# A change to a kernel

A Trainium2 kernel in Tile. Each change is traced through the code before it is run; then its result is given, and at the end why.

## The reference

~~~python
import numpy as np
import jax
import jax.numpy as jnp
def _softmax(x, axis=-1):
    return jax.nn.softmax(x, axis=axis)
def _gelu(x):
    return jax.nn.gelu(x, approximate=True)
def _silu(x):
    return jax.nn.silu(x)
def _sigmoid(x):
    return jax.nn.sigmoid(x)
def _layernorm(x, axis=-1, eps=1e-5):
    m = jnp.mean(x, axis=axis, keepdims=True)
    v = jnp.var(x, axis=axis, keepdims=True)
    return (x - m) / jnp.sqrt(v + eps)
def _scatter_add(tgt, idx, src, axis=0):
    return tgt.at[idx].add(src)
def _segment_sum(src, seg, n):
    return jax.ops.segment_sum(src, seg, n)
kernel_name = 'mk_conv_preact_d2_conv_nchw256_f8a961'
def setup_inputs(seed: int = 0):
    np.random.seed(seed)
    _w = jnp.asarray
    def _rec_inputs():
        import jax
        import jax.numpy as jnp
        _gk = jax.random.key(seed)
        x = -0.0002928 + 1 * jax.random.normal(jax.random.fold_in(_gk, 1), (4, 256, 64, 64), jnp.float32)
        return x
    x = _rec_inputs()
    def _L0_conv_setup():
        import jax, jax.numpy as jnp
        import numpy as np
        from jax import lax
        NUM_HEADS = 8
        HEAD_DIM = 32
        DIM = NUM_HEADS * HEAD_DIM
        SR = 2
        B, H, W = (4, 64, 64)
        key = jax.random.key(seed)
        ks = jax.random.split(key, 6)
        x = jax.random.normal(ks[0], (B, DIM, H, W), dtype=jnp.float32)
        Wq = jax.random.normal(ks[1], (DIM, DIM), dtype=jnp.float32) * (1.0 / np.sqrt(DIM))
        Wk = jax.random.normal(ks[2], (DIM, DIM, SR, SR), dtype=jnp.float32) * (1.0 / np.sqrt(DIM * SR * SR))
        Wv = jax.random.normal(ks[3], (DIM, DIM, SR, SR), dtype=jnp.float32) * (1.0 / np.sqrt(DIM * SR * SR))
        rel_h = jax.random.normal(ks[4], (1, NUM_HEADS, HEAD_DIM, 1, H // SR), dtype=jnp.float32)
        rel_w = jax.random.normal(ks[5], (1, NUM_HEADS, HEAD_DIM, W // SR, 1), dtype=jnp.float32)
        return {'x': x, 'Wq': Wq, 'Wk': Wk, 'Wv': Wv, 'rel_h': rel_h, 'rel_w': rel_w}
    _L0_conv_all = _L0_conv_setup()
    _L0_conv_in = {k: v for k, v in _L0_conv_all.items() if k in ('Wq', 'Wk', 'Wv', 'rel_h', 'rel_w', )}
    del _L0_conv_all
    def _L1_conv_setup():
        import jax, jax.numpy as jnp
        import numpy as np
        from jax import lax
        DIM = 256
        NUM_HEADS = 8
        AREA = 4
        HEAD_DIM = DIM // NUM_HEADS
        def _conv1x1(x, w, b):
            return jnp.einsum('bchw,oc->bohw', x, w) + b[None, :, None, None]
        def _dwconv7(x, w, b):
            y = lax.conv_general_dilated(x, w, window_strides=(1, 1), padding=[(3, 3), (3, 3)], dimension_numbers=('NCHW', 'OIHW', 'NCHW'), feature_group_count=x.shape[1])
            return y + b[None, :, None, None]
        key = jax.random.key(seed)
        ks = jax.random.split(key, 7)
        B, C, H, W = (4, DIM, 64, 64)
        x = jax.random.normal(ks[0], (B, C, H, W), dtype=jnp.float32)
        s = 0.02
        w_qkv = jax.random.normal(ks[1], (3 * C, C), dtype=jnp.float32) * s
        b_qkv = jnp.zeros((3 * C,), dtype=jnp.float32)
        w_pe = jax.random.normal(ks[2], (C, 1, 7, 7), dtype=jnp.float32) * s
        b_pe = jnp.zeros((C,), dtype=jnp.float32)
        w_proj = jax.random.normal(ks[3], (C, C), dtype=jnp.float32) * s
        b_proj = jnp.zeros((C,), dtype=jnp.float32)
        return {'x': x, 'w_qkv': w_qkv, 'b_qkv': b_qkv, 'w_pe': w_pe, 'b_pe': b_pe, 'w_proj': w_proj, 'b_proj': b_proj}
    _L1_conv_all = _L1_conv_setup()
    _L1_conv_in = {k: v for k, v in _L1_conv_all.items() if k in ('w_qkv', 'b_qkv', 'w_pe', 'b_pe', 'w_proj', 'b_proj', )}
    del _L1_conv_all
    return {
        "x": x,
        "L0_conv_Wq": _L0_conv_in["Wq"],
        "L0_conv_Wk": _L0_conv_in["Wk"],
        "L0_conv_Wv": _L0_conv_in["Wv"],
        "L0_conv_rel_h": _L0_conv_in["rel_h"],
        "L0_conv_rel_w": _L0_conv_in["rel_w"],
        "L1_conv_w_qkv": _L1_conv_in["w_qkv"],
        "L1_conv_b_qkv": _L1_conv_in["b_qkv"],
        "L1_conv_w_pe": _L1_conv_in["w_pe"],
        "L1_conv_b_pe": _L1_conv_in["b_pe"],
        "L1_conv_w_proj": _L1_conv_in["w_proj"],
        "L1_conv_b_proj": _L1_conv_in["b_proj"],
    }
def reference(x, L0_conv_Wq, L0_conv_Wk, L0_conv_Wv, L0_conv_rel_h, L0_conv_rel_w, L1_conv_w_qkv, L1_conv_b_qkv, L1_conv_w_pe, L1_conv_b_pe, L1_conv_w_proj, L1_conv_b_proj):
    import jax
    import jax.numpy as jnp
    def _L0_conv_ref(x, Wq, Wk, Wv, rel_h, rel_w):
        import jax, jax.numpy as jnp
        import numpy as np
        from jax import lax
        NUM_HEADS = 8
        HEAD_DIM = 32
        DIM = NUM_HEADS * HEAD_DIM
        SR = 2
        B, H, W = (4, 64, 64)
        b, c, h, w = x.shape
        nh, hd = (NUM_HEADS, HEAD_DIM)
        scale = hd ** (-0.5)
        dn = ('NCHW', 'OIHW', 'NCHW')
        q = jnp.einsum('oc,bchw->bohw', Wq, x).reshape(b, nh, hd, h * w)
        k = lax.conv_general_dilated(x, Wk, window_strides=(SR, SR), padding='VALID', dimension_numbers=dn).reshape(b, nh, hd, -1)
        v = lax.conv_general_dilated(x, Wv, window_strides=(SR, SR), padding='VALID', dimension_numbers=dn).reshape(b, nh, hd, -1)
        attn = jnp.einsum('bhdn,bhdm->bhnm', q, k)
        pos = (rel_h + rel_w).reshape(nh, hd, -1)
        attn = attn + jnp.einsum('bhdn,hdm->bhnm', q, pos)
        attn = jax.nn.softmax(attn * scale, axis=-1)
        out = jnp.einsum('bhdm,bhnm->bhdn', v, attn).reshape(b, c, h, w)
        return out
    def _L1_conv_ref(x, w_qkv, b_qkv, w_pe, b_pe, w_proj, b_proj):
        import jax, jax.numpy as jnp
        import numpy as np
        from jax import lax
        DIM = 256
        NUM_HEADS = 8
        AREA = 4
        HEAD_DIM = DIM // NUM_HEADS
        def _conv1x1(x, w, b):
            return jnp.einsum('bchw,oc->bohw', x, w) + b[None, :, None, None]
        def _dwconv7(x, w, b):
            y = lax.conv_general_dilated(x, w, window_strides=(1, 1), padding=[(3, 3), (3, 3)], dimension_numbers=('NCHW', 'OIHW', 'NCHW'), feature_group_count=x.shape[1])
            return y + b[None, :, None, None]
        B, C, H, W = x.shape
        N = H * W
        nh, hd, area = (NUM_HEADS, HEAD_DIM, AREA)
        Na = N // area
        Ba = B * area
        qkv = _conv1x1(x, w_qkv, b_qkv)
        qkv = qkv.reshape(B, 3 * C, N).transpose(0, 2, 1)
        qkv = qkv.reshape(Ba, Na, nh, 3, hd)
        q = qkv[:, :, :, 0, :]
        k = qkv[:, :, :, 1, :]
        v = qkv[:, :, :, 2, :]
        scale = jnp.asarray(hd, x.dtype) ** (-0.5)
        attn = jnp.einsum('bihd,bjhd->bhij', q, k) * scale
        attn = jax.nn.softmax(attn, axis=-1)
        out = jnp.einsum('bhij,bjhd->bihd', attn, v)
        out = out.reshape(B, N, C)
        v_full = v.reshape(B, N, C)
        out = out.reshape(B, H, W, C).transpose(0, 3, 1, 2)
        v_full = v_full.reshape(B, H, W, C).transpose(0, 3, 1, 2)
        out = out + _dwconv7(v_full, w_pe, b_pe)
        return _conv1x1(out, w_proj, b_proj)
    def _gn(v, G=32, eps=1e-5):
        B_, C_, H_, W_ = v.shape
        g = v.reshape(B_, G, C_ // G, H_, W_)
        m = jnp.mean(g, axis=(2, 3, 4), keepdims=True)
        s = jnp.var(g, axis=(2, 3, 4), keepdims=True)
        return ((g - m) / jnp.sqrt(s + eps)).reshape(v.shape)
    def _ln_c(v, eps=1e-6):
        m = jnp.mean(v, axis=1, keepdims=True)
        s = jnp.var(v, axis=1, keepdims=True)
        return (v - m) / jnp.sqrt(s + eps)
    def _ln_t(v, eps=1e-5):
        m = jnp.mean(v, axis=-1, keepdims=True)
        s = jnp.var(v, axis=-1, keepdims=True)
        return (v - m) / jnp.sqrt(s + eps)
    def _to_tokens(v):
        B_, C_, H_, W_ = v.shape
        return v.reshape(B_, C_, H_ * W_).transpose(0, 2, 1)
    def _from_tokens(t, like):
        B_, C_, H_, W_ = like.shape
        return t.transpose(0, 2, 1).reshape(B_, C_, H_, W_)
    x = x + _L0_conv_ref(_gn(x), L0_conv_Wq, L0_conv_Wk, L0_conv_Wv, L0_conv_rel_h, L0_conv_rel_w)
    x = x + _L1_conv_ref(_gn(x), L1_conv_w_qkv, L1_conv_b_qkv, L1_conv_w_pe, L1_conv_b_pe, L1_conv_w_proj, L1_conv_b_proj)
    return x
~~~

## The kernel

This version passes the check below. Parts that the changes do not touch are left out, as marked.

~~~python
from collections import deque
from contextlib import ExitStack
import concourse.bass as bass
import concourse.tile as tile
from concourse import mybir
from concourse.masks import make_identity
from concourse._compat import with_exitstack
FP = mybir.dt.float32
I32 = mybir.dt.int32
AF = mybir.ActivationFunctionType
ALU = mybir.AluOpType
AX = mybir.AxisListType
P = 128
B, C, HH, WW = 4, 256, 64, 64
N = HH * WW
# ... lines 16 to 18 left out
TA = N // NAREA
RA = HH // NAREA
MK = 1024
NKT = MK // P
CH = 512
NCH = N // CH
# ... lines 25 to 30 left out
TY, TX, NY, XT, NP, TC = 16, 2, 4, WW // 2 + 4, 88, 8
# ... lines 32 to 38 left out
BLOCKS = [("A", b) for b in range(B)] + [("B", b) for b in range(B)]
UNITS = 2 * NCH
PHASES = -(-2 * len(BLOCKS) * UNITS * NKT // 3)
# ... lines 42 to 59 left out
):
# ... lines 61 to 129 left out
    turn = [0]
    def ps_pair(name):
        turn[0] += 1
        return ps_banks(turn[0] % 3, name)
    def ps_side(name):
        if now[0] < 0:
            return ps_pair(name)[:, 0, :]
        return psum.tile([P, CH], FP, tag="side", name=name, bufs=1)
    plan = {}
    def at(g, j, f):
        g, j = g + int(j // NKT), int(j % NKT)
# ... lines 141 to 151 stand in the diff
        next(side[0][1], None)
        if side[0][0] == 0:
# ... lines 154 to 163 stand in the diff
        else:
            quick.append(f)
    stats, norms = {}, {}
    def stats_of(key):
        if key not in stats:
            stats[key] = pool.tile([P, CT, NCH, 6], FP, tag="st", name=f"st_{key[0]}{key[1]}", bufs=2)
        return stats[key]
    def plan_norm(key, g, j):
        name = f"{key[0]}{key[1]}"
        made = {}
        def aggregate():
# ... lines 175 to 178 left out
            for t in range(CT):
                V.bn_aggr(out=mv[:, t, :], in_=stats[key][:, t].rearrange("p c s -> p (c s)"))
# ... lines 181 to 188 left out
        def variances():
# ... lines 190 to 192 left out
            norm = pool.tile([P, 2, CT], FP, tag="norm", name=f"norm_{name}", bufs=8)
            shift, rstd = norm[:, 0, :], norm[:, 1, :]
# ... lines 195 to 197 left out
            norms[key] = shift, rstd
# ... lines 199 to 201 left out
    def normalize(key, dst, src, t, by_vector=False):
        while key not in norms:
            while begun():
                advance()
            quick.popleft()()
        shift, rstd = norms[key]
# ... lines 208 to 213 left out
    def k_tile(key):
        return pool.tile([P, 2, MK], FP, tag="k", name="k_" + "_".join(map(str, key)), bufs=2)
    def v_tile(key):
        return pool.tile([P, NKT, C], FP, tag="v", name="v_" + "_".join(map(str, key)), bufs=2)
# ... lines 218 to 231 left out
    def score_product(out, s, h, cols):
        g, j = divmod(s, NKT)
        rows, unit = slice(HD * h, HD * h + HD), units[g]
# ... lines 235 to 237 left out
    def scores(f):
# ... lines 239 to 246 left out
        if half is not None:
# ... lines 248 to 254 left out
        if half is not None:
# ... lines 256 to 259 left out
        def exp_full(n):
            g, j = divmod(full, NKT)
# ... lines 262 to 267 left out
        def exp_half():
            if half is None:
                return
            (g, j), u = divmod(half[0], NKT), half[1]
# ... lines 272 to 278 left out
    def weighted(s, av, u=None):
        g, j = divmod(s, NKT)
        unit, v = units[g], units[g][3]()
        for h in range(4):
            if u is None:
# ... lines 284 to 287 left out
            T.matmul(
                out, lhsT=v[:, j, unit[0] * P + HD * h : unit[0] * P + HD * h + HD], rhs=rhs,
                start=(j == 0 and not u), stop=(j == NKT - 1), skip_group_check=True,
            )
    def add_up(s, n):
        g = s // NKT
# ... lines 294 to 296 left out
    def divisors(g, *extra):
        dens[g] = ps_side("den") if g < len(units) - 1 else ps_pair("den")[:, 0, :]
        acc = accs.pop(g)
        sets = [lambda h: acc[:, 2 * (h % 2) + h // 2, :]] + [lambda h: made_p[s, h % 2][:, h // 2, :] for s in extra]
        for n, p in enumerate(sets):
# ... lines 302 to 306 left out
    def divide(g, unit):
        if g == len(units) - 1:
            rb = pool.tile([P, CH], FP, tag="p", name="rb", bufs=PB)
            V.reciprocal(rb, dens[g])
            V.tensor_mul(unit[4]()[:, unit[0], :], avs.pop(g), rb)
            spare.extend((dens.pop(g), rb))
# ... lines 313 to 316 left out
        S.copy(den_sb, dens.pop(g))
        G.dma_start(rows, den_sb[0:P:HD, :])
        G.dma_start(few[:, 0, :], rows.rearrange("h (q n) -> (h q) n", n=CH // HD))
        made = {}
        def reciprocals():
            rb = made["rb"] = pool.tile([P, CH], FP, tag="rb", name="rb", bufs=1)
            recs = dram.tile([4, CH], FP, tag="recs", name=f"recs_{g}", bufs=4)
            V.reciprocal(few[:, 1, :], few[:, 0, :])
            V.tensor_reduce(sums[:, :, g], few, AX.X, ALU.add)
            G.dma_start(recs.rearrange("h (q n) -> (h q) n", n=CH // HD), few[:, 1, :])
            for h in range(4):
                G.dma_start(rb[HD * h : HD * h + HD, :], recs[h : h + 1, :].to_broadcast([HD, CH]))
# ... lines 329 to 335 stand in the diff
        return atts[key]
    def plan_a(b, u, prep):
        key = ("A", b)
        early = prep - (5 if b else 0)
        areas = {}
        seen = {}
        def look(c):
            seen[c] = first[c] if b == 0 else load_chunk(b, c, "xs")
        def add_stats(c):
            for t in range(CT):
                V.bn_stats(out=stats_of(key)[:, t, c, :], in_=seen[c][:, t, :])
        taps = {}
        def load(a):
            areas[a] = [first[2 * a + half] if b == 0 else load_chunk(b, 2 * a + half, "xa") for half in range(2)]
        def make_taps(a, n):
            t, i, half = n // 4, n // 2 % 2, n % 2
            if n == 0:
                h = pool.tile([P, CT, TA], FP, tag="h", name=f"taps_{b}_{a}", bufs=3)
                taps[a] = h.rearrange("p t (u w n) -> p t u w n", u=2, w=2)
            normalize(
                key,
                taps[a][:, t, i, :, P * half : P * half + P].rearrange("p w (i j) -> p w i j", j=32),
                areas[a][half].rearrange("p t (i u j w) -> p t u w i j", u=2, w=2, j=32)[:, t, i], t,
                b == 0 and a == 0 and half == 1,
            )
            if n == 7:
                areas.pop(a)
# ... lines 363 to 368 stand in the diff
                product(
                    ps, lhsT=wk0_sb[:, t, 2 * i + w, qd * P : (qd + 1) * P], rhs=taps[a][:, t, i, w],
                    start=(n == 0), stop=(n == 7),
                )
                if n % 2 and n < 7:
                    yield
            S.copy(k[:, qd, a * 256 : (a + 1) * 256], ps)
            if a == NAREA - 1:
                rows = k[:, qd, :].rearrange("p (i j) -> p i j", j=32)
                V.tensor_add(rows, rows, relh_sb[:, qd : qd + 1, :].to_broadcast([P, 32, 32]))
                V.tensor_add(rows, rows, relw_sb[:, qd, :].unsqueeze(2).to_broadcast([P, 32, 32]))
                if qd == 1:
                    ks[key] = k
# ... lines 382 to 387 stand in the diff
                product(
                    ps, lhsT=taps[a][:, t, i, w, m * P : (m + 1) * P], rhs=wv0_sb[:, t, 2 * i + w, :],
                    start=(n == 0), stop=(n == 7),
                )
                if n % 2 and n < 7:
                    yield
            S.copy(v[:, 2 * a + m, :], ps)
            if a == NAREA - 1 and m == 1:
                vs[key] = v
        for c in range(NCH):
            at(early + c // 2, 4 * (c % 2), lambda c=c: look(c))
            at(early + c // 2, 4 * (c % 2) + 3, lambda c=c: add_stats(c))
        plan_norm(key, early + 4 if b != 1 else 0, 1)
        for a in range(NAREA):
# ... lines 402 to 408 stand in the diff
        xcs, hqs, made_q = {}, {}, {}
        def fetch(c):
            hqs[c] = load_chunk(b, c, "hq")
# ... lines 412 to 417 stand in the diff
            for t in range(CT):
                product(
                    ps, lhsT=wq0_sb[:, t, qd * P : (qd + 1) * P], rhs=hq[:, t, :], start=(t == 0), stop=(t == CT - 1)
                )
                if t == 0:
                    yield
            S.copy(made_q[c][:, qd, :], ps)
            if qd == 1:
                qs["A", b, c] = made_q.pop(c)
                hqs.pop(c)
        def load_residual(c):
            xcs[c] = load_chunk(b, c, "xc")
        def add_residual(c):
            V.tensor_add(xcs[c], xcs[c], atts["A", b, c])
        def store_chunk(c):
            xc = xcs.pop(c)
            for t in range(CT):
                V.bn_stats(out=stats_of(("B", b))[:, t, c, :], in_=xc[:, t, :])
            nc.sync.dma_start(xmid[b][c], xc)
        for c in range(NCH):
# ... lines 438 to 444 stand in the diff
            at(g + 4, 2, lambda c=c: store_chunk(c))
        return [
            (
                n % 2,
                lambda n=n: need(qs, ("A", b, n // 2))[:, n % 2, :],
                lambda: need(ks, key),
                lambda: need(vs, key),
                lambda n=n: att_of(("A", b, n // 2)),
            )
            for n in range(UNITS)
        ]
    def plan_b(b, u):
        key = ("B", b)
        hs = {}
        def load(a):
            hs[a] = pool.tile([P, CT, TA], FP, tag="h", name=f"h1_{b}_{a}", bufs=3)
            for half in range(2):
                nc.sync.dma_start(hs[a][:, :, half * CH : (half + 1) * CH], xmid[b][2 * a + half])
        def norm(a, t):
# ... lines 464 to 469 stand in the diff
            for t in range(CT):
                product(
                    ps, lhsT=wqkv_sb[:, t, 1, qd * P : (qd + 1) * P],
                    rhs=hs[a][:, t, half * CH : (half + 1) * CH], start=(t == 0), stop=(t == CT - 1),
                )
                if t == 0:
                    yield
            S.activation(
                k[:, qd, :].rearrange("p (r f t x) -> p t r f x", r=4, f=TX, t=4)[:, 2 * half : 2 * half + 2],
                ps.rearrange("p (t r x f) -> p t r f x", t=2, r=4, f=TX), AF.Identity, bias=bqkv_sb[:, 1, qd : qd + 1],
            )
            if qd == 1 and half == 1:
                ks["B", b, a] = k
        def load_v(a, n):
            vcs[a, n] = pool.tile([P, 2, 4 * TX, XT], FP, tag="vc", name=f"vc_{b}_{a}_{n}", bufs=4)
            nc.sync.dma_start(vcs[a, n], vala[b][a][:, :, 2 * n : 2 * n + 2].rearrange("t c h f x -> (t c) h f x"))
        def make_v(a, n):
            if n == 0:
                kvs["v"] = v_tile(("B", b, a))
            v, vc = kvs["v"], vcs.pop((a, n))
            V.transpose(
                out=v[:, :, 2 * n * HD : 2 * (n + 1) * HD].rearrange("p j (h x) -> p h j x", h=2),
                in_=vc[:, :, :, 1 : 1 + WW // TX],
            )
# ... lines 494 to 499 stand in the diff
            for t in range(CT):
                product(
                    ps, lhsT=wqkv_sb[:, t, 0, qd * P : (qd + 1) * P],
                    rhs=hs[c // 2][:, t, (c % 2) * CH : (c % 2 + 1) * CH],
                    start=(t == 0), stop=(t == CT - 1),
                )
                if t == 0:
                    yield
            S.activation(q[:, qd, :], ps, AF.Identity, bias=bqkv_sb[:, 0, qd : qd + 1])
            if qd == 1:
                qs["B", b, c] = q
        for a in range(NAREA):
# ... lines 512 to 518 stand in the diff
                at(g - 3, 1 + 2 * n, lambda a=a, n=n: load_v(a, n))
                at(g - 2, 1 + 2 * n, lambda a=a, n=n: make_v(a, n))
        for c in range(NCH):
            at(u + 2 * c - 2, 4, lambda c=c: soon_tasks([(2, make_q, c, qd) for qd in range(2)]))
        rest, made_x = {}, {}
        def load_residual(c):
# ... lines 525 to 530 stand in the diff
            for y in range(c * RC, (c + 1) * RC):
                n, r = y // TY, TY - 1 - y % TY
                nc.sync.dma_start(
                    cv[:, t, :].rearrange("p (f r x) -> p r f x", f=TX, r=RC)[:, y - c * RC],
                    conv[b][t * P : (t + 1) * P, r * TX : (r + 1) * TX, n, :],
                )
        def by_column(a):
            return a.rearrange("p (f q) -> p q f", f=TX)
        def add_conv(c, ts=range(CT)):
            cv, att = rest[c], atts["B", b, c]
            for t in ts:
                V.scalar_tensor_tensor(
# ... lines 543 to 545 left out
        def project(c, to):
# ... lines 547 to 556 left out
            if to == 1:
                rest.pop(c)
                nc.sync.dma_start(ov[b][:, :, c * CH : (c + 1) * CH], made_x.pop(c))
        def project_last(c):
            cv, xm, ps = rest[c], made_x[c], [ps_pair("ops")[:, 0, :] for _ in range(CT)]
            for t in range(CT):
                if t == CT - 1:
                    divide(len(units) - 1, units[-1])
                    add_conv(c, [t])
                    for n in range(2):
                        V.tensor_reduce(sums[:, n, len(units) - 1 :], spare[n], AX.X, ALU.add)
# ... lines 568 to 572 left out
            within = pool.tile([P, 2 * len(units)], FP, tag="p", name="within", bufs=PB)
# ... lines 574 to 598 left out
        return [
            (
                n % 2,
                lambda n=n: need(qs, ("B", b, n // 2))[:, n % 2, :],
                lambda n=n: need(ks, ("B", b, n // 4)),
                lambda n=n: need(vs, ("B", b, n // 4)),
# ... lines 605 to 608 left out
    def plan_zeros(g):
# ... lines 610 to 621 left out
        def taps():
# ... lines 623 to 630 left out
        def matrices(k, dcs):
            if k not in made:
                made[k] = pool.tile([NP, 2, TY, TX * TC], FP, tag="band", name=f"made_{k}", bufs=2)
            band = made[k]
            for dc in dcs:
                p = NP // 2 * (dc // 2 % 2) + dc % 2
                nc.sync.dma_start(
                    band[p : p + 2 * (TY + 6) - 1 : 2, dc // 4],
                    bass.AP(
                        tensor=bands.tensor, offset=bands.offset + (k * BY * BX + TX + 5 - dc) * TC,
                        ap=[[BX * TC, TY + 6], [BX * TC, TY], [1, TX * TC]],
                    ),
                )
            if TX + 5 in dcs:
                nc.sync.dma_start(mats[k], made.pop(k))
        at(g, 0, zeros)
        at(g, 4, taps)
# ... lines 648 to 654 stand in the diff
            made["h"] = chunk_tile(f"hv_{b}_{c}")
            nc.sync.dma_start(made["h"], xmid[b][c])
        def norm(t):
# ... lines 658 to 665 stand in the diff
                product(
                    ps, lhsT=wqkv_sb[:, tt, 2, t * P : (t + 1) * P], rhs=h[:, tt, :],
                    start=(tt == 0), stop=(tt == CT - 1),
                )
                if tt == 0:
                    yield
            S.activation(
                vout[:, :, :, 1 : 1 + WW // TX], ps.rearrange("p (r x f) -> p r f x", r=RC, f=TX), AF.Identity,
                bias=bqkv_sb[:, 2, t : t + 1],
            )
            for n in range(2):
                nc.sync.dma_start(
                    vala[b][c // 2][2 * (c % 2) + n, :, 4 * t : 4 * t + 4].rearrange("c h f x -> h c (f x)"),
                    vout[:, 4 * n : 4 * n + 4].rearrange("p r f x -> p (r f x)"),
                )
            out = vout.rearrange("p r f x -> p r (f x)")
            for f in range(TX):
                at_row = (1 - f) * (XT - 1)
                nc.sync.dma_start(
                    vals[b][HALO + c * RC : HALO + (c + 1) * RC, f, t * P : (t + 1) * P, :].rearrange("r p x -> p r x"),
                    out[:, :, at_row : at_row + XT],
                )
            if t == CT - 1:
                stored[b, c] = True
# ... lines 690 to 698 stand in the diff
        if not shares:
            return
        b, k = shares[0]
        for c in range(NCH):
            if must:
                need(stored, (b, c))
            elif (b, c) not in stored:
                return
        shares.popleft()
        row, size = C * XT, TC * XT
        if b and (b * (C // TC) + k) % 3 == 2:
            place = const.tile([P, 2 * CT * 4 * C], FP, tag="wkv", name=f"share_{b}_{k}")
            n = 2 * NY * size
            xs = place[:NP, :n].rearrange("p (h y c x) -> p h y c x", h=2, y=NY, c=TC)
            band = place[:NP, n : n + 2 * TY * TX * TC].rearrange("p (h y m) -> p h y m", h=2, y=TY)
# ... lines 714 to 720 stand in the diff
            nc.sync.dma_start(
                xs[p : p + NP // 2, a // 2].rearrange("p y c x -> p y (c x)")[:, :, : size - 3],
                bass.AP(
                    tensor=vals[b].tensor, offset=vals[b].offset + k * size + a,
                    ap=[[row, NP // 2], [TY * TX * row, NY], [1, size - 3]],
                ),
            )
    def convolve(b, n):
# ... lines 729 to 735 stand in the diff
                        T.matmul(
                            ps[HD * m : HD * m + HD, (2 * k + i) * size : (2 * k + i + 1) * size].rearrange(
                                "p (y x) -> p y x", y=NY
                            ),
                            lhsT=band[:, half].rearrange("p y (x c) -> p (y x) c", c=TC)[:, :, 4 * i + m],
                            rhs=xs[:, half, :, 4 * i + m, : WW // TX], start=(half == 0), stop=(half == 1),
                        )
            if k == 0:
                load_share(False)
                yield
        out = pool.tile([P, 4, size], FP, tag="cout", name=f"cout_{b}_{n}", bufs=2)
        S.copy(out.rearrange("p i y -> p (i y)"), ps)
        nc.sync.dma_start(
# ... lines 749 to 761 stand in the diff
        if layer == "A":
            units += plan_a(b, u, u - UNITS)
            plan_norm(("B", b), u + UNITS + 2, 3)
        else:
            units += plan_b(b, u)
# ... lines 767 to 775 stand in the diff
    for g, j in sorted(k for k in plan if k[0] < 0):
        do(g, j)
        while side:
            advance()
    engines = mybir.EngineType
    ctx.enter_context(
        tc.manual_schedule(engines={engines.PE, engines.Activation, engines.DVE, engines.Pool, engines.SP})
    )
    final = len(units) - 1
    av_of, weights_left, sums_left, opened = {}, {}, {}, set()
    to_add, to_divide = deque(), deque()
    def accumulate(s, u):
        g = s // NKT
        if g not in weights_left:
            av_of[g] = psum.tile([P, CH], FP, tag="av", name="av", bufs=1)
            weights_left[g] = 2 * NKT
        weighted(s, av_of[g], u)
        weights_left[g] -= 2 if u is None else 1
        if weights_left[g] <= 2 * (NKT - 1):
            opened.add(g)
    def evict(g):
        if weights_left[g] == 0 and g in av_of:
            avs[g] = pool.tile([P, CH], FP, tag="av", name="av_sb", bufs=2)
            S.copy(avs[g], av_of.pop(g))
    def add_ready():
        for _ in range(len(to_add)):
            s, n = to_add.popleft()
            g = s // NKT
            if s % NKT and g not in opened:
                to_add.append((s, n))
                continue
            if s % NKT and s != last - 1:
                add_up(s, n)
            sums_left[g] = sums_left.get(g, 2 * NKT) - 1
# ... lines 810 to 816 stand in the diff
        return done
    def boundary(parts):
# ... lines 819 to 826 stand in the diff
            full, half = parts_of(f)
            mine = sorted(([half] if half else []) + [(full, None)], key=lambda b: b[0])
        due = bool(to_divide)
        exps[0]()
        add_ready()
        due = bool(to_divide) if f >= PHASES else due
        exps[1]()
        cut = boundary(before)
        for s, u in before[:cut]:
            accumulate(s, u)
# ... lines 837 to 843 stand in the diff
            if g < final:
                divide(g, units[g])
            waiting = 0
        elif cut or waiting > 4 or due or f >= PHASES:
            side_parts(4 if waiting > 8 else 2)
        elif boundary(mine):
            side_parts(1 if begun() else 2 if waiting >= 4 else 0)
        else:
            side_parts(1)
        for s, u in before[cut:]:
            accumulate(s, u)
        add_ready()
        if f >= PHASES:
            side_parts(2)
        if before:
            evict(before[-1][0] // NKT)
        if quick and not begun():
            quick.popleft()()
# ... lines 862 to 867 stand in the diff
class PairUnit:
    def __init__(self, group, qd, s):
        self.group, self.qd, self.s = group, qd, s
@with_exitstack
def general_path(
    ctx: ExitStack,
    tc: tile.TileContext,
    x: bass.AP,
    wq0: bass.AP,
    wk0: bass.AP,
    wv0: bass.AP,
# ... lines 879 to 887 left out
):
# ... lines 889 to 895 left out
    def load_x(b):
        tiles = []
        for a in range(NAREA):
            xt = pool.tile([P, CT, TA], FP, tag="x", name=f"x_{a}", bufs=5)
            nc.sync.dma_start(xt, xv[bass.ds(b, 1)].rearrange("o p t n -> p (o t) n")[:, :, a * TA : (a + 1) * TA])
            tiles.append(xt)
# ... lines 902 to 998 left out
    def v_tile(name):
        v = pool.tile([P, NKT, NH // 2, 3, HD], FP, tag="v", name=name, bufs=2)
        for kt in range(NKT):
# ... lines 1002 to 1005 left out
    def spread_heads(tiles, cols, ps, bias):
        for i in range(4):
            dst = tiles[i % 2][64 * (i // 2) : 64 * (i // 2) + 32, cols]
            rows = slice(32 * i, 32 * i + 32)
            if bias is None:
# ... lines 1011 to 1057 left out
    def weighted(u, av, kt, p):
        for i in range(2):
            T.matmul(
                av[64 * i : 64 * i + 64, :], lhsT=u.v[:, kt, 2 * u.qd + i, u.s : u.s + 2, :],
                rhs=p[:, i, :], start=(kt == 0), stop=(kt == NKT - 1),
# ... lines 1063 to 1071 left out
    def attend(groups, side):
        units = [PairUnit(g, g % 2, s) for g in range(len(groups)) for s in range(2)]
# ... lines 1074 to 1076 left out
        open_unit(units[0])
        for n in range(8):
            max_item(units[0], n)
        max_join(units[0])
        max_rows(units[0])
        for ui, u in enumerate(units):
            nx = units[ui + 1] if ui + 1 < len(units) else None
            u.v, u.att = u.v_of(), u.att_of()
            av = psum.tile([P, CH], FP, tag="av", name="av", bufs=1)
            todo = side.get(ui, [])
            done = 0
            before = None
            for j in range(NKT):
                p = probs(u, j)
                if nx is not None:
# ... lines 1092 to 1099 left out
                if before is not None:
                    weighted(u, av, j - 1, before)
                before = p
                upto = (len(todo) * (j + 1)) // NKT
                for f in todo[done:upto]:
                    f()
                done = upto
            weighted(u, av, NKT - 1, before)
# ... lines 1108 to 1110 left out
    def layer0(b, xs):
        st = stats_tile(f"st0")
        for a in range(NAREA):
            for half in range(2):
                add_stats(st, xs[a], a, half)
# ... lines 1116 to 1118 left out
        for a in range(NAREA):
            h = pool.tile([P, CT, RP * WW], FP, tag="h", name=f"h_0kv_{a}", bufs=2)
            taps = h[:, :, :TA].rearrange("p t (u w n) -> p t u w n", u=2, w=2)
            pixels = xs[a].rearrange("p t (i u j w) -> p t u w i j", u=2, w=2, j=32)
            for t in range(CT):
                for u in range(2):
                    V.tensor_scalar(
                        taps[:, t, u].rearrange("p w (i j) -> p w i j", j=32), pixels[:, t, u],
                        mean[:, t : t + 1], rstd[:, t : t + 1], ALU.subtract, ALU.mult,
                    )
            for qd in range(2):
                ps = ps_any(f"k0ps_{a}_{qd}", True)[:, :256]
                for n in range(8):
                    t, u, w = n // 4, n // 2 % 2, n % 2
                    T.matmul(
                        ps, lhsT=wk0_sb[:, t, 2 * u + w, qd * P : (qd + 1) * P],
                        rhs=taps[:, t, u, w], start=(n == 0), stop=(n == 7),
# ... lines 1136 to 1146 left out
            for m in range(2):
                ps = ps_any(f"v0ps_{a}_{m}", True)[:, :C]
                for n in range(8):
                    t, u, w = n // 4, n // 2 % 2, n % 2
                    T.matmul(
                        ps, lhsT=taps[:, t, u, w, m * P : (m + 1) * P],
# ... lines 1153 to 1156 left out
        hs, qs, atts = {}, {}, {}
        def make_h(a):
            hs[a] = normed(xs, mean, rstd, a * RA, (a + 1) * RA, f"0_{a}")
        def make_q(g, wide=False):
            c, qd = g // 2, g % 2
            qs[g] = pair_tiles("q", CH, 4, f"q0_{g}")
            project_heads(
                qs[g], slice(0, CH), wq0_sb[:, :, qd * P : (qd + 1) * P], hs[c // 2],
# ... lines 1165 to 1170 left out
        def add_residual(c):
            a, half = c // 2, c % 2
            xc = xs[a][:, :, half * CH : (half + 1) * CH]
            G.tensor_tensor(xc, xc, atts[c], ALU.add)
        def finish(c):
            add_stats(st1, xs[c // 2], c // 2, c % 2)
# ... lines 1177 to 1180 left out
        side = {u: [] for u in range(2 * ngroups)}
        for a in range(1, NAREA):
            side[8 * a - 4].append(lambda a=a: make_h(a))
        for g in range(1, ngroups):
            side[2 * g - 2].append(lambda g=g: make_q(g))
        for c in range(7):
            side[4 * c + 4].append(lambda c=c: add_residual(c))
            side[4 * c + 5].append(lambda c=c: finish(c))
        make_h(0)
        make_q(0, True)
        attend(groups, side)
# ... lines 1192 to 1194 left out
    def layer1(b, xs, st):
        mean, rstd = group_stats(st, f"1")
        hs, qs, ks, vs, atts, pads, accs = {}, {}, {}, {}, {}, {}, {}
        def rows_of(a):
            return max(0, a * RA - HALO), min(HH, (a + 1) * RA + HALO)
        def make_h(a):
            hs[a] = normed(xs, mean, rstd, *rows_of(a), f"1_{a}")
# ... lines 1202 to 1204 left out
        def make_q(g, wide=False):
            a, half, qd = g // 4, g // 2 % 2, g % 2
            qs[g] = pair_tiles("q", CH, 4, f"q1_{g}")
            project_heads(
                qs[g], slice(0, CH), wqkv_sb[:, :, 0, qd * P : (qd + 1) * P], hs[a],
                own(a, half * CH, CH), bqkv_sb[:, 0, qd : qd + 1], f"q1ps_{g}", wide,
            )
        def make_k(a, qd, half, wide=False):
            if half == 0:
                ks[a, qd] = k_tiles(f"k1_{a}_{qd}")
            project_heads(
                ks[a, qd], slice(half * CH, (half + 1) * CH), wqkv_sb[:, :, 1, qd * P : (qd + 1) * P],
                hs[a], own(a, half * CH, CH), bqkv_sb[:, 1, qd : qd + 1],
                f"k1ps_{a}_{qd}_{half}", wide,
            )
        def make_v(a, m, wide=False):
# ... lines 1221 to 1223 left out
            for n in range(2):
                for t in range(CT):
                    T.matmul(
                        ps[:, n * C : (n + 1) * C], lhsT=hs[a][:, t, own(a, (2 * m + n) * P, P)],
# ... lines 1228 to 1234 left out
        def make_pad(a, t):
# ... lines 1236 to 1239 left out
            for lo in range(r0, r1, 8):
# ... lines 1241 to 1243 left out
                for tt in range(CT):
                    T.matmul(
                        ps[:, :n], lhsT=wqkv_sb[:, tt, 2, t * P : (t + 1) * P],
                        rhs=hs[a][:, tt, (lo - r0) * WW : (hi - r0) * WW],
# ... lines 1248 to 1275 left out
        def finish(a, half):
# ... lines 1277 to 1281 left out
            for to in range(CT):
# ... lines 1283 to 1288 left out
                V.scalar_tensor_tensor(
                    o[:, to, :], ps, bproj_sb[:, to : to + 1], xs[a][:, to, cols], ALU.add, ALU.add
# ... lines 1291 to 1301 left out
        side = {u: [] for u in range(2 * ngroups)}
        for a in range(NAREA):
            u0 = 8 * a
            if a > 0:
                side[u0 - 4].append(lambda a=a: make_h(a))
                for half in range(2):
                    side[u0 - 3].append(lambda a=a, half=half: make_k(a, 0, half))
                for m in range(4):
                    side[u0 - 2 + m // 2].append(lambda a=a, m=m: make_v(a, m))
                for half in range(2):
                    side[u0 - 1 + half].append(lambda a=a, half=half: finish(a - 1, half))
            for half in range(2):
                side[u0].append(lambda a=a, half=half: make_k(a, 1, half))
        for g in range(1, ngroups):
            side[2 * g - 2].append(lambda g=g: make_q(g))
        for a in range(NAREA):
            u0 = 8 * a
            for t in range(CT):
                side[u0 + 1].append(lambda a=a, t=t: make_pad(a, t))
            for n in range(49):
                side[u0 + 2 + n // 10].append(lambda a=a, n=n: tap(a, n))
# ... lines 1323 to 1328 left out
        attend(groups, side)
        for half in range(2):
            finish(NAREA - 1, half)
    with tc.For_i(0, B, 1) as b:
        xs = load_x(b)
        layer1(b, xs, layer0(b, xs))
def two_attention_layers(tc: tile.TileContext, *args: bass.AP):
    nc = tc.nc
    with tc.tile_pool(name="verdict", bufs=1) as pool:
        bad = pool.tile([1, 1], I32, name="bad")
        direct_path(tc, *args, bad)
# ... lines 1340 to 1342 left out
        with tc.If(count > 0):
            general_path(tc, *args)
# ... lines 1345 to 1347 left out
):
# ... lines 1349 to 1367 left out
    args = [
        nc.dram_tensor(f"in_{k}", v.shape, mybir.dt.from_np(v.dtype), kind="ExternalInput").ap()
        for k, v in given.items()
    ]
    args.append(nc.dram_tensor("out_0", (B, C, N), FP, kind="ExternalOutput").ap())
    with tile.TileContext(nc) as tc:
        two_attention_layers(tc, *args)
    r = run_bass_kernel_spmd(nc, [{f"in_{k}": v for k, v in given.items()}], core_ids=[0])
    return np.asarray(r.results[0]["out_0"]).reshape(B, C, HH, WW)
~~~

## The check

Each version is built for the chip and then run in the instruction-level simulator with its race detector on. The run must end, and the outputs must be finite and agree with the reference within bounds. A version can fail by a data race, a semaphore race, a deadlock, NaN or inf, wrong values, a read of memory that it has not written, or a refusal by the build. The simulator fills memory that was never written with NaN and refuses most reads of bytes that still belong to an earlier tile. Tile gives a tile its slot at its first write; tiles of one tag take their slots in the order in which the code first writes them, while other ready work may be reordered; a deadlock over slots is found when the kernel is built.

## Change 1, to the kernel above

~~~diff
--- before.py
+++ after.py
@@ -141,11 +141,26 @@
         plan.setdefault((g, j), []).append(f)
     side, quick = deque(), deque()
     now, last = [-1], len(BLOCKS) * UNITS * NKT
-    def task(parts, f, *args):
-        side.append([parts, f(*args), False])
+    phase = [0]
+    def task(parts, f, *args, ready=None):
+        side.append([parts, f(*args), False, ready])
+    def choose():
+        if begun():
+            return
+        able = [n for n, (_, _, _, ready) in enumerate(side) if ready is None or ready()]
+        for n in sorted(able, key=lambda n: side[n][3] is None):
+            if True:
+                side.rotate(-n)
+                mine = side.popleft()
+                side.rotate(n)
+                side.appendleft(mine)
+                return True
+        return False
+    def waiting_parts():
+        return sum(parts for parts, _, started, ready in side if started or ready is None or ready())
     def soon_tasks(tasks):
         for n, (parts, f, *args) in enumerate(tasks):
-            side.insert((1 if side and side[0][2] else 0) + n, [parts, f(*args), False])
+            side.insert((1 if side and side[0][2] else 0) + n, [parts, f(*args), False, None])
     def advance():
         side[0][0] -= 1
         side[0][2] = True
@@ -154,10 +169,20 @@
             side.popleft()
     def need(made, key):
         while key not in made:
+            choose()
             advance()
         return made[key]
     def begun():
         return bool(side) and side[0][2]
+    norms_left = deque()
+    def later(token, f):
+        if now[0] < 0:
+            f()
+        else:
+            norms_left.append((token, f))
+    def settle(token):
+        while any(t == token for t, _ in norms_left):
+            norms_left.popleft()[1]()
     def soon(f):
         if now[0] < 0:
             f()
@@ -329,7 +354,7 @@
         def multiply():
             V.tensor_mul(unit[4]()[:, unit[0], :], avs.pop(g), made["rb"])
         at(*((g + 2, 0) if g < len(units) - 2 else (g + 1, 6)), reciprocals)
-        at(*((g + 3, 0) if g < len(units) - 3 else (g + 2, 6) if g < len(units) - 2 else (g + 2, 0)), multiply)
+        at(g + 2, 6 if g < len(units) - 2 else 0, multiply)
     def att_of(key):
         if key not in atts:
             atts[key] = pool.tile([P, CT, CH], FP, tag="att", name="att_" + "_".join(map(str, key)), bufs=1)
@@ -363,6 +388,7 @@
         def make_k(a, qd):
             if "k" not in taps:
                 taps["k"] = k_tile(key)
+            settle(("taps", b, a))
             k, ps = taps["k"], ps_side(f"k0ps_{b}_{a}_{qd}")[:, :256]
             for n in range(8):
                 t, i, w = n // 4, n // 2 % 2, n % 2
@@ -382,6 +408,7 @@
         def make_v(a, m):
             if "v" not in taps:
                 taps["v"] = v_tile(key)
+            settle(("taps", b, a))
             v, ps = taps["v"], ps_side(f"v0ps_{b}_{a}_{m}")[:, :C]
             for n in range(8):
                 t, i, w = n // 4, n // 2 % 2, n % 2
@@ -402,7 +429,7 @@
             g = prep + (2 + 3.4 * a if b else 6 + 2.2 * a)
             at(0, int(NKT * (g - 1.6)), lambda a=a: load(a))
             for n in range(8):
-                at(0, int(NKT * (g - 1.1)) + n, lambda a=a, n=n: make_taps(a, n))
+                at(0, int(NKT * (g - 1.1)) + n, lambda a=a, n=n: later(("taps", b, a), lambda: make_taps(a, n)))
             for n in range(2):
                 at(0, int(NKT * (g + 0.6 * n)), lambda a=a, n=n: task(4, make_k, a, n))
                 at(0, int(NKT * (g + 0.6 * n + 1.2)), lambda a=a, n=n: task(4, make_v, a, n))
@@ -412,6 +439,7 @@
         def norm_chunk(c, t):
             normalize(key, hqs[c][:, t, :], hqs[c][:, t, :], t)
         def make_q(c, qd):
+            settle(("hq", b, c))
             if qd == 0:
                 made_q[c] = pool.tile([P, 2, CH], FP, tag="q", name=f"q0_{b}_{c}", bufs=2)
             hq, ps = hqs[c], ps_side(f"q0ps_{b}_{c}_{qd}")
@@ -438,7 +466,7 @@
             g = u + 2 * c
             at(g - 3, 4, lambda c=c: fetch(c))
             for t in range(CT):
-                at(g - 2, 1 + 2 * t, lambda c=c, t=t: norm_chunk(c, t))
+                at(g - 2, 1 + 2 * t, lambda c=c, t=t: later(("hq", b, c), lambda: norm_chunk(c, t)))
             at(g - 2, 4, lambda c=c: soon_tasks([(2, make_q, c, qd) for qd in range(2)]))
             at(g + 3, 0, lambda c=c: load_residual(c))
             at(g + 4, 1, lambda c=c: add_residual(c))
@@ -464,6 +492,7 @@
             normalize(key, hs[a][:, t, :], hs[a][:, t, :], t)
         kvs, vcs = {}, {}
         def make_k(a, qd, half):
+            settle(("hs", b, a))
             if qd == 0 and half == 0:
                 kvs["k"] = k_tile(("B", b, a))
             k, ps = kvs["k"], ps_side(f"k1ps_{b}_{a}_{qd}_{half}")
@@ -494,6 +523,7 @@
             if n == 3:
                 vs["B", b, a] = v
         def make_q(c, qd):
+            settle(("hs", b, c // 2))
             if qd == 0:
                 kvs["q"] = pool.tile([P, 2, CH], FP, tag="q", name=f"q1_{b}_{c}", bufs=2)
             q, ps = kvs["q"], ps_side(f"q1ps_{b}_{c}_{qd}")
@@ -512,7 +542,7 @@
             g = u + 4 * a
             at(g - 6, 3, lambda a=a: load(a))
             for t in range(CT):
-                at(g - 5, 2 + 3 * t, lambda a=a, t=t: norm(a, t))
+                at(g - 5, 2 + 3 * t, lambda a=a, t=t: later(("hs", b, a), lambda: norm(a, t)))
             for n in range(4):
                 at(g - 4, 1 + 4 * n, lambda a=a, n=n: task(2, make_k, a, n // 2, n % 2))
             for n in range(4):
@@ -525,6 +555,7 @@
             made_x[c] = chunk_tile(f"xm_{b}_{c}")
             nc.sync.dma_start(made_x[c], xmid[b][c])
         def load_rest(c, t):
+            need(convolved, b)
             if t == 0:
                 rest[c] = chunk_tile(f"cv_{b}_{c}")
             cv = rest[c]
@@ -648,7 +679,7 @@
         for k in range(C // TC):
             for n in range(TX + 6):
                 at(g + 1, 6 * k + n, lambda k=k, n=n: matrices(k, [n]))
-    stored = {}
+    stored, convolved, written = {}, {}, [-9, -9]
     def plan_values(b, c, start):
         made = {}
         def load():
@@ -658,8 +689,10 @@
             normalize(("B", b), made["h"][:, t, :], made["h"][:, t, :], t)
         def values(t):
             vout = pool.tile([P, RC, TX, XT], FP, tag="vout", name=f"vout_{b}_{c}_{t}", bufs=2)
+            written.append(phase[0])
             V.memset(vout[:, :, :, 0], 0.0)
             V.memset(vout[:, :, :, 1 + WW // TX :], 0.0)
+            settle(("hv", b, c))
             h = made["h"]
             ps = ps_side(f"vals_ps_{b}_{c}_{t}")
             for tt in range(CT):
@@ -690,9 +723,9 @@
         when = int(start * NKT)
         at(0, when - 3, load)
         for t in range(CT):
-            at(0, when + 5 + t, lambda t=t: norm(t))
+            at(0, when + 5 + t, lambda t=t: later(("hv", b, c), lambda: norm(t)))
         for t in range(CT):
-            at(0, when + 7, lambda t=t: task(2, values, t))
+            at(0, when + 7, lambda t=t: task(2, values, t, ready=lambda: written[-2] + 4 <= phase[0]))
     loaded = {}
     shares = deque((b, k) for b in range(B) for k in range(C // TC))
     def load_share(must):
@@ -714,7 +747,7 @@
         else:
             band = pool.tile([NP, 2, TY, TX * TC], FP, tag="band", name=f"band_{b}_{k}", bufs=2)
             xs = pool.tile([NP, 2, NY, TC, XT], FP, tag="rows", name=f"rows_{b}_{k}", bufs=2)
-        loaded[b, k] = band, xs
+        loaded[b, k] = band, xs, phase[0]
         nc.sync.dma_start(band, mats[k])
         for a in range(4):
             p = NP // 2 * (a % 2)
@@ -729,7 +762,7 @@
         size = NY * WW // TX
         ps = ps_side(f"conv_ps_{b}_{n}")
         for k in range(2):
-            band, xs = loaded.pop((b, 2 * n + k))
+            band, xs, _ = loaded.pop((b, 2 * n + k))
             for i in range(2):
                 for half in range(2):
                     for m in range(4):
@@ -749,13 +782,17 @@
             conv[b][16 * n : 16 * n + 16].rearrange("(i c) m y x -> (c m) i (y x)", i=4), out
         )
         load_share(False)
+        if n == C // 16 - 1:
+            convolved[b] = True
         yield
     def plan_conv(b, n, start):
         when = int(start * NKT)
         room = 3 if b else 2
         for _ in range(room if n == 0 else 0):
             at(0, when - 8, lambda: len(loaded) < room and load_share(True))
-        at(0, when, lambda: task(2, convolve, b, n))
+        def ready():
+            return all(k in loaded and loaded[k][2] + 3 <= phase[0] for k in ((b, 2 * n), (b, 2 * n + 1)))
+        at(0, when, lambda: task(2, convolve, b, n, ready=ready))
     units = []
     for i, (layer, b) in enumerate(BLOCKS):
         u = i * UNITS
@@ -767,9 +804,9 @@
     plan_zeros(2)
     for b in range(B):
         for c in range(NCH):
-            plan_values(b, c, (18.4, 46, 55, 80)[b] + (1.7, 0.8, 1.2, 1.6)[b] * c)
+            plan_values(b, c, (18.4, 46, 54.5, 77)[b] + (1.7, 0.8, 1.2, 1.6)[b] * c)
         for n in range(C // 16):
-            plan_conv(b, n, (33, 54.5, 67.5, 96.5)[b] + (0.85, 0.75, 0.95, 0.95)[b] * n)
+            plan_conv(b, n, (33, 54.5, 71, 92.5)[b] + (0.9, 0.85, 0.95, 1.1)[b] * n)
     def do(g, j):
         for f in plan.pop((g, j), []):
             f()
@@ -810,7 +847,9 @@
             if sums_left[g] == 0:
                 to_divide.append(g)
     def side_parts(budget):
-        mine, done = side[0] if side else None, 0
+        if not choose() and not begun():
+            return 0
+        mine, done = side[0], 0
         while done < budget and side and side[0] is mine:
             advance()
             done += 1
@@ -819,8 +858,8 @@
         return next((n for n in range(1, len(parts)) if parts[n][0] // NKT != parts[0][0] // NKT), 0)
     f = step = 0
     before = []
-    while f < PHASES or before or plan or side or quick or to_add or to_divide:
-        now[0] = step
+    while f < PHASES or before or plan or side or quick or norms_left or to_add or to_divide:
+        now[0], phase[0] = step, f
         exps = scores(f) if f < PHASES else [lambda: None] * 3
         mine = []
         if f < PHASES:
@@ -837,7 +876,7 @@
         if cut:
             evict(before[0][0] // NKT)
         exps[2]()
-        waiting = sum(n for n, *_ in side)
+        waiting = waiting_parts()
         if due and not begun():
             g = to_divide.popleft()
             divisors(g, *([last - 1] if g == final else []))
@@ -862,6 +901,8 @@
         while step < -(-3 * (f + 1) // 2):
             do(*divmod(step, NKT))
             step += 1
+        if norms_left:
+            norms_left.popleft()[1]()
         before = mine
         to_add.extend((s, n) for s, u in mine for n in ((0, 1) if u is None else (2 + u,)))
         f += 1
~~~

### Trace

1. Hunks in order.
 - `task` entries gain a fourth field `ready`. `choose` moves an able entry to the front of `side`, and `waiting_parts` and `soon_tasks` follow the new shape.
 - `need` calls `choose` before `advance`. `norms_left`, `later` and `settle` are added.
 - `multiply` moves from (g+3,0) to (g+2,6). This touches tags `att`, `av` and `rb`.
 - A `make_k`, `make_v` and `make_q` settle `taps` and `hq`. B `make_k` and `make_q` settle `hs`. The matching norms are wrapped in `later`.
 - `load_rest` needs `convolved[b]`.
 - `values` records `written`, settles `hv`, and gets a `ready` test. Tag `vout` is involved.
 - `loaded` holds a phase, `convolve` unpacks three fields, and its task has a `ready` test. Tags `band` and `rows` are involved.
 - Start times of values and convolutions change. `side_parts`, the loop condition and the end of the loop body follow.

2. Does `choose` keep `side` intact? With entries 0..4 and n=2, `rotate(-2)` gives 2,3,4,0,1. `popleft` takes 2, `rotate(2)` gives 0,1,3,4, and `appendleft` puts 2 first. For n=0 nothing changes. When an entry has started, `choose` returns None, and `if not choose() and not begun()` still lets `side_parts` go on. So one generator is open at a time, and the one-slot `side` PSUM tag is never claimed by a second task in the middle of a group. `divisors` still runs only under `due and not begun()`.

3. Does every tuple shape agree? Both insertions make four fields. `side[0][0]`, `[1]` and `[2]` keep their meaning in `advance`. `loaded[b, k] = band, xs, phase[0]` is matched by `band, xs, _` and by `loaded[k][2]`. `phase` is `[0]` before the loop, and `written` starts `[-9, -9]`, so `written[-2] + 4 <= phase[0]` holds at first.

4. Does reading always follow the deferred norm? Taps of area a are queued over eight successive steps, while a phase is about 1.5 steps and pops one entry, so a backlog may remain when `make_k` starts. `settle(("taps", b, a))` then pops until no such token remains, before the first `product`. With `later(..., lambda: make_taps(a, n))` the inner lambda captures the outer parameters, so a and n are right. `hq`, `hs` and `hv` have the same call before their first matmul. In `values`, `h = made["h"]` follows the settle. Nothing reads a raw tile.

5. Can `settle` re-enter a running generator? `normalize` runs `while begun(): advance()` if its key is missing from `norms`. Inside a task `begun()` is true, and `next` on an executing generator would raise. The tight case is key ("B",0): `plan_norm` at u+18 = (18,3), step 147. Its first `hv` norm is at int(147.2)+5 = 152. The queue is also popped at the loop end, outside any generator, in the iteration that queued it. A head entry popped there forces the norm safely. At that time the `hq` entries of unit 18 (steps 145 and 147) have had phases to leave, and taps of A2 area 0 end at step 142. The first `values` is queued at 154, after that pop. B1 has far more room: it is ready near 34 and values start at 46. This closes on the printed times.

6. Does the earlier `multiply` collide on `rb` or `av`? Reciprocals of g are at (g+2,0), multiply at (g+2,6), and the next reciprocals at (g+3,0), so the single `rb` slot has its reader emitted before the next writer. `avs[g]` is evicted shortly after step 8(g+1), well before 8(g+2)+6. For g = len-2 the pair stays (g+1,6) and (g+2,0); for g = len-3 multiply stays (g+2,6).

7. Tag `att` has one slot. Chunk c is first written by unit u+2c at (u+2c+2,6), two steps earlier than before. In A the previous chunk's reader is `add_residual(c-1)` at (u+2c+2,1), ahead of it, and the second unit's multiply for c-1 is at (u+2c+1,6), before that reader. For B the times of `add_conv` are in left-out lines. If one lay after step 6 of that unit, the slot would wait on a later reader; no printed line shows that.

8. Can `convolve` run without its shares? Readiness demands both keys. `load_share(True)` at when-8 forces all of `stored` for b; each `convolve` then consumes two shares and calls `load_share(False)` twice, which succeeds within b. For b=0, two loaded, n=0 pops k=0, loads (0,2), pops k=1, loads (0,3). For n=1 both are present, and three phases pass at most as delay. The last n=15 tries b+1 and may return harmlessly; the three calls at n==0 refill to `room`. The `need` fallback could advance an unready front entry only if nothing is able, yet plain tasks are always able. For `need(stored, ...)` the convolutions of b-1 end at 46.5, 67.25 and 85.25, against share loads at 53.5, 70 and 91.5, so none should remain.

9. Does putting ready tasks first overrun a weight? Share (1,0) has 32 % 3 = 2 and takes tag `wkv`. A3's last `make_v` is scheduled at 46 and `need(vs, ("A",3))` forces it near unit 48. Share (1,0) needs values of b=1, whose last is at 46+5.6 = 51.6 plus 7 steps. So the weight readers are emitted first.

10. Is `need(convolved, b)` satisfiable? Last convolutions are scheduled at 46.5, 67.25, 85.25 and 109, before B blocks at 64, 80, 96 and 112. The old end for b=3 was 110.75, so less is asked now. The key is set before the last `yield`, after the store to `conv`, so a reader is emitted after the writes and Tile orders the DRAM tile.

11. Does longer residence of shared tiles close a slot cycle? `vout` writes are spaced at four phases per two tiles, against 4.27 phases per chunk for b=1, so the queue keeps up. `h` taps tiles are now first written at the deferred pop, in order. `chunk_tile` slots are in left-out lines, so the margin for `hv`, `hq` and `xm` cannot be counted; delays are a few phases.

12. Termination: the loop tests `norms_left`, one is popped per trip, and `phase` grows, so time-based readiness is always met.

13. Nothing printed breaks. The riskiest new access is the earlier first write of `att`, closed in A by `add_residual` at (g+4,1) before (g+4,6). Left risk is a slot deadlock through hidden B times or chunk slots. The forecast is a pass.

Verdict before the run: it passes the check (chance of passing: 69 in 100).

### Result

The version passed the check.

## Why change 1 passed

A near version produced NaN or inf:

~~~text
NonfiniteError: conv_3_125 has 1024 nan elements, 12.5%
~~~

From that version to this one:

~~~diff
--- before.py
+++ after.py
@@ -148,6 +148,7 @@
         if begun():
             return
-        for n, (_, _, _, ready) in enumerate(side):
-            if ready is None or ready():
+        able = [n for n, (_, _, _, ready) in enumerate(side) if ready is None or ready()]
+        for n in sorted(able, key=lambda n: side[n][3] is None):
+            if True:
                 side.rotate(-n)
                 mine = side.popleft()
@@ -169,4 +170,5 @@
     def need(made, key):
         while key not in made:
+            choose()
             advance()
         return made[key]
@@ -554,4 +556,5 @@
             nc.sync.dma_start(made_x[c], xmid[b][c])
         def load_rest(c, t):
+            need(convolved, b)
             if t == 0:
                 rest[c] = chunk_tile(f"cv_{b}_{c}")
@@ -677,5 +680,5 @@
             for n in range(TX + 6):
                 at(g + 1, 6 * k + n, lambda k=k, n=n: matrices(k, [n]))
-    stored, written = {}, [-9, -9]
+    stored, convolved, written = {}, {}, [-9, -9]
     def plan_values(b, c, start):
         made = {}
@@ -780,4 +783,6 @@
         )
         load_share(False)
+        if n == C // 16 - 1:
+            convolved[b] = True
         yield
     def plan_conv(b, n, start):
@@ -787,5 +792,5 @@
             at(0, when - 8, lambda: len(loaded) < room and load_share(True))
         def ready():
-            return all(k in loaded and loaded[k][2] + 4 <= phase[0] for k in ((b, 2 * n), (b, 2 * n + 1)))
+            return all(k in loaded and loaded[k][2] + 3 <= phase[0] for k in ((b, 2 * n), (b, 2 * n + 1)))
         at(0, when, lambda: task(2, convolve, b, n, ready=ready))
     units = []
@@ -800,7 +805,7 @@
     for b in range(B):
         for c in range(NCH):
-            plan_values(b, c, (18.4, 46, 55, 80)[b] + (1.7, 0.8, 1.2, 1.6)[b] * c)
+            plan_values(b, c, (18.4, 46, 54.5, 77)[b] + (1.7, 0.8, 1.2, 1.6)[b] * c)
         for n in range(C // 16):
-            plan_conv(b, n, (33, 54.5, 67.5, 96.5)[b] + (0.85, 0.75, 0.95, 0.95)[b] * n)
+            plan_conv(b, n, (33, 54.5, 71, 92.5)[b] + (0.9, 0.85, 0.95, 1.1)[b] * n)
     def do(g, j):
         for f in plan.pop((g, j), []):
~~~

The change could most easily break where `load_rest` reads `conv[b]`, since convolutions are now delayed by `ready` tests on `loaded` and `phase[0]`. In the passing version `need(convolved, b)` opens `load_rest`. It calls `choose()` and `advance()` until the task with `n == C // 16 - 1` sets `convolved[b] = True`, after its store to `conv[b]` has been issued. Only then is the load written down, so Tile sees the write before the read.

The near version gated the tasks but had no such wait in `load_rest`; the planned time of the load is in left-out lines. A `load_rest` piece `conv[b][t * P : (t + 1) * P, r * TX : (r + 1) * TX, n, :]` holds 128 × 2 × 32 = 8192 elements. One `convolve` writes 16 channels of it, 16 × 2 × 32 = 1024, which is 12.5%. The message's 1024 NaN in `conv_3_125` therefore match one convolution of image 3 not yet issued, likely the last. The start of the last one also moved from 96.5 + 0.95 · 15 = 110.75 to 92.5 + 1.1 · 15 = 109; how much that, the ready-first order in `choose` or the shorter wait of three phases would help alone was not run.

In the kernel before the change the tasks ran in queue order with no `ready` test. The rule comes from the code and the check: Tile cannot order a read behind a write emitted later, and unwritten memory is NaN.

On a chip. No chip run of this version is shown, and a pass in the simulator leaves that open.

The trace in hindsight. The forecast was right. Step 10 decided it: it placed the `convolved` flag after the store and the reader after the flag. It treated the wait only as satisfiable and did not say that the new `ready` tests made it necessary. It also did not show that task 15 cannot overtake task 14; the ordered shares and a `room` of at most 3 give that.



Step 8 left a gap: "plain tasks are always able" does not show that one is queued. Steps 7 and 11 rested on left-out lines, namely the times of `add_conv` and the slots of `chunk_tile`; the pass settles both for this build. Step 13 ranked `att` as riskiest, while the near run failed at `conv`.

To carry over. When queued producers gain readiness tests that can delay them, check that each consumer waits for the producer's completion flag in program order, and not only for a planned step number.
